# A change to a kernel

A Trainium2 kernel in raw Bass. Each change is traced through the code before it is run; then its result is given, and at the end why.

## The inputs

The reference program's inputs, by name, type and shape:

~~~text
x: float32 [3125, 128]
src: int32 [53125]
dst: int32 [53125]
edge_attr_128: float32 [53125, 128]
edge_attr_64: float32 [53125, 64]
L0_gnn_w1: float32 [320, 128]
L0_gnn_b1: float32 [128]
L0_gnn_w2: float32 [128, 128]
L0_gnn_b2: float32 [128]
L0_gnn_wg: float32 [320, 128]
L0_gnn_bg: float32 [128]
L0_gnn_wu: float32 [256, 128]
L0_gnn_bu: float32 [128]
L1_gnn_W_neigh: float32 [128, 128]
L1_gnn_W_self: float32 [128, 128]
L1_gnn_b_self: float32 [128]
L2_gnn_W1: float32 [128, 128]
L2_gnn_a1s: float32 [128]
L2_gnn_a1d: float32 [128]
L2_gnn_We1: float32 [128, 128]
L2_gnn_ae1: float32 [128]
L2_gnn_b1: float32 [128]
L2_gnn_W2: float32 [128, 128]
L2_gnn_a2s: float32 [128]
L2_gnn_a2d: float32 [128]
L2_gnn_We2: float32 [128, 128]
L2_gnn_ae2: float32 [128]
L2_gnn_b2: float32 [128]
L3_gnn_W_l0: float32 [128, 128]
L3_gnn_b_l0: float32 [128]
L3_gnn_W_r0: float32 [128, 128]
L3_gnn_gamma0: float32 [128]
L3_gnn_beta0: float32 [128]
L3_gnn_W_l1: float32 [128, 128]
L3_gnn_b_l1: float32 [128]
L3_gnn_W_r1: float32 [128, 128]
L3_gnn_gamma1: float32 [128]
L3_gnn_beta1: float32 [128]
~~~

## The kernel

This version passes the check below. Parts that the changes do not touch are left out, as marked.

~~~python
from contextlib import ExitStack, contextmanager, nullcontext
import concourse.bass as bass
from concourse import mybir
ALU = mybir.AluOpType
ACT = mybir.ActivationFunctionType
AX = mybir.AxisListType.X
F32 = mybir.dt.float32
BF16 = mybir.dt.bfloat16
F8 = mybir.dt.float8e4
F16 = mybir.dt.float16
I32 = mybir.dt.int32
P = 128
J = 4
BE = P * J
W = P // 2
LB = 2
UN = 2 * LB
PAIRS = J // 2
WP, WA, WB, OFF = 20, 12, 16, 4
NSB, AT_DENSE = 8, 7
BODY = 8
TICKS = UN * PAIRS
# ... lines 23 to 26 left out
def build_program(nc, a, out):
# ... lines 28 to 31 left out
    NB = -(-E // BE)
# ... lines 33 to 36 left out
    NT = -(-(N + W) // P)
    NODES = NT * P
    FT, FR = N // P, N % P
# ... lines 40 to 47 left out
    def sb(name, shape, dt=F32):
        return ctx.enter_context(nc.sbuf_tensor(name, shape, dt))
    def sem(name):
        return ctx.enter_context(nc.semaphore(name))
# ... lines 52 to 79 left out
    bank = [ctx.enter_context(nc.psum_tensor(f"bank{i}", [P, 512], F32)) for i in range(8)]
    ident = sb("ident", [P, P])
# ... lines 82 to 86 left out
    node = sb("node", [P, 1])
# ... lines 88 to 97 left out
    scratch = sb("scratch", [P, NODES])
# ... lines 99 to 106 left out
    def cut_blocks(sizes, widths, places):
        return [(sum(sizes[:k]), size, widths[k], places[k]) for k, size in enumerate(sizes)]
    SBP, ATP, LEAP, REST = PAIRS * SB_BATCHES, PAIRS * AT_DENSE, NSB - 1, 48
    M_BLOCKS = cut_blocks([SBP] * LEAP + [18, SBP - 18], [416] * LEAP + [292, 136], [0] * (LEAP + 1) + [292])
    A_BLOCKS = cut_blocks([ATP] * LEAP + [ATP // 2] * 2, [232] * LEAP + [120] * 2, [0] * (LEAP + 1) + [120])
    LAST = len(M_BLOCKS)
    M_COLS, A_COLS = [max(at + width for _, _, width, at in blocks) for blocks in (M_BLOCKS, A_BLOCKS)]
    assert max(M_COLS, A_COLS) <= 512 and LAST == len(A_BLOCKS)
    MROW, AROW = [-(-used // 4) * 4 for used in (SBP, ATP)]
    place_m, origin_m = sb("place_m", [1, NSB * MROW], I32), sb("origin_m", [1, LAST], I32)
# ... lines 117 to 122 stand in the diff
    aux_n = sb("aux_n", [P, NT, 4])
    deg = sb("deg", [P, NT])
    pen_f = sb("pen_f", [NB, BE])
    pen_b = sb("pen_b", [NB, BE])
# ... lines 127 to 130 left out
    CHUNK = [slice(t0, t1) for t0, t1 in zip([0] + DONE, DONE)]
    assert len(DONE) == LAST
    FAR = [NB * PAIRS, NSB * ATP, NB * J - 1, NB * PAIRS - 1, 2 * LAST, 2 * LAST, LAST - 1]
    too_far = flat_of(cur)[0:1, 1024:1024 + sum(FAR)]
# ... lines 135 to 169 left out
    def prologue():
        with phase("pro") as (tmp, sem):
            src_s, dst_s = tmp("src_s", [NB, BE], I32), tmp("dst_s", [NB, BE], I32)
            before, after = tmp("before", [NB, 2], I32), tmp("after", [NB, 2], I32)
# ... lines 174 to 179 left out
            high = tmp("high", [P, 1])
# ... lines 181 to 187 left out
            weights, turned, copied = sem("weights"), sem("turned"), sem("copied")
# ... lines 189 to 193 left out
            at = {}
# ... lines 195 to 197 left out
            with nc.Block() as block:
                @block.vector
                def _(dve):
                    def after_(name):
                        dve.wait_ge(v, at[name])
# ... lines 203 to 214 left out
                    dve.memset(before[:, :], -1).then_inc(padded, 1)
# ... lines 216 to 303 left out
                    counted("high", dve.tensor_scalar(high[:, :], part0[:, :], float(W), -float(W), ALU.is_ge, ALU.mult))
# ... lines 305 to 361 left out
                def _(sp):
# ... lines 363 to 381 left out
                    for g in range(NG):
                        rows = slice(cut(g).start * P, cut(g).stop * P)
# ... lines 384 to 389 left out
                def _(act):
                    half = FT // 2 // GROUP * GROUP
# ... lines 392 to 483 left out
    GROUP = 4
    GROUPS = [range(t, min(t + GROUP, NT)) for t in range(0, NT, GROUP)]
    NG = len(GROUPS)
# ... lines 487 to 493 left out
    def reach(engine, s, n):
        if n > 0:
            engine.wait_ge(s, n)
# ... lines 497 to 544 left out
    def update(name):
        with phase(name) as (sb, sem):
            a_made, summed = sem("a_made"), sem("summed")
# ... lines 548 to 553 left out
            with nc.Block() as block:
# ... lines 555 to 576 left out
                def _(dve):
                    link = chain(dve, v)
                    def mean(g):
                        dve.wait_ge(a_made, g + 1)
                        for n, t in enumerate(GROUPS[g]):
                            dve.scalar_tensor_tensor(out=y_sb[:, t, :], in0=bank[g % ZB][:, n * P:(n + 1) * P],
                                                     scalar=rdeg[:, t:t + 1], in1=y_sb[:, t, :],
                                                     op0=ALU.mult, op1=ALU.add).then_inc(summed, 1)
                    def measure(g):
                        dve.wait_ge(summed, tiles_to(g))
# ... lines 587 to 607 left out
    def add_window(dve, seg, b, n, added):
        settle(dve)
        start = dve.value_load(base[0:1, bass.ds(b, 1)], min_val=0, max_val=N)
        to = acc[:, bass.ds(start, W)]
        done(dve, added, n)
        dve.tensor_tensor(to, to, seg, ALU.add).then_inc(added, 1)
    def load_indices(sp, idx, b, u, idx_in):
        sp.dma_start(idx[:, u * LB:(u + 1) * LB, :], src_idx[:, bass.ds(b, LB), :]).then_inc(idx_in[u], 16)
    def loaded_starts(engine, frm, most=N):
        _, values = nc.values_load_multi_w_load_instructions(
# ... lines 618 to 620 left out
    def self_parts(sem, x_from, w_self, w_neigh, b, spare, xT, flip=False, residual=False, w=None):
        weights, flipped = sem("w_loaded"), sem("w_flipped")
        turned, copied, made, taken, joined = sem("x_turned"), sem("x_copied"), sem("self_made"), sem("self_taken"), sem("self_joined")
# ... lines 624 to 629 left out
        def turn_weights(pe):
            if flip:
                pe.wait_ge(weights, 48)
                pe.transpose(spare[:, 0:P], w[:, 0:P], ident[:, :])
                pe.transpose(spare[:, P:2 * P], w[:, P:2 * P], ident[:, :]).then_inc(flipped, 1)
        def turn(pe, g, r=0):
# ... lines 636 to 640 left out
            mm.then_inc(turned, 1)
# ... lines 642 to 645 left out
        def copy(act, g, r=0):
            act.wait_ge(turned, r * NG + g + 1)
            act.copy(xT[:, 0:len(GROUPS[g]) * P], spare[:, 0:len(GROUPS[g]) * P]).then_inc(copied, 1)
# ... lines 649 to 664 left out
        return load, turn_weights, place_weights, turn, copy, multiply, take, [turned, copied, made, taken, joined]
    def gated_pass(w_self, w_neigh, b):
        with phase("gated") as (sb, sem):
            we, w2 = sb("we", [P, 2 * P]), sb("w2", [P, P])
            b2, b2_res = sb("b2", [P, P]), sb("b2_res", [P, P])
            b2_part = sb("b2_part", [P, 3, P], BF16)
            b2_rows = sb("b2_rows", [P, 2, P], BF16)
            ones_b = sb("ones_b", [P, P], BF16)
# ... lines 673 to 679 stand in the diff
            we_g, we_T, ae_c = sb("we_g", [P, 2, P]), sb("we_T", [P, 2, P]), sb("ae_c", [P, 2])
            ae_in, ae_turned, ae_taken, ae_made = [sem(n) for n in ("ae_in", "ae_turned", "ae_taken", "ae_made")]
            rows = sb("rows", [P, TICKS, 2, 2 * P])
            pre, sig = sb("pre", [P, 2, 2, 2 * P]), sb("sig", [P, 4, 2, 2 * P])
            silu, siluT, msg = sb("silu", [P, 2, 2, P]), sb("siluT", [P, 2, 2, P]), sb("msg", [P, 2, 2, P])
# ... lines 685 to 688 left out
            loaded, ready = sem("loaded"), sem("ready")
            ea64_in, ea128_in = [[sem(f"{n}_in{u}") for u in range(UN // LB)] for n in ("ea64", "ea128")]
            relr_in = [sem(f"relr_in{u}") for u in range(UN // LB)]
            q_in = [sem(f"q_in{u}") for u in range(UN)]
            rows_in = [kept_sem(f"gated_rows_in{i}") for i in range(TICKS)]
# ... lines 694 to 712 stand in the diff
                return q // PAIRS, q % PAIRS, q // PAIRS % UN
            def rounds_of(engine):
                return engine.Fori(0, engine.value_load(rounds[0:1, 0:1], min_val=1, max_val=MAX_ROUNDS))
# ... lines 716 to 718 left out
            with nc.Block() as block:
                @block.sync
                def _(sp):
                    clear_spent(sp)
                    for half in (low, high):
                        sp.dma_start(we[half, 0:P], a["L0_gnn_w1"][2 * P:2 * P + DE, :]).then_inc(loaded, 16)
                        sp.dma_start(we[half, P:2 * P], a["L0_gnn_wg"][2 * P:2 * P + DE, :]).then_inc(loaded, 16)
# ... lines 726 to 728 left out
                    def load_edges(b):
                        u = b // LB % (UN // LB)
                        reach(sp, ea_turned, (b + LB - UN) * PAIRS)
                        for to, name, landed in ((ea64, "edge_attr_64", ea64_in[u]), (ea128, "edge_attr_128", ea128_in[u])):
# ... lines 733 to 735 left out
                            else:
                                e0, at = (NB - 1) * BE, (u + 1) * LB - 1
                                sp.dma_start(to[:, u * LB:at, :, :], a[name][e0 - (LB - 1) * BE:e0, :]
# ... lines 739 to 743 left out
                    def load_rel(b):
                        u = b // LB % (UN // LB)
                        reach(sp, hotT_ready, b + LB - UN)
                        for c, half in ((0, high), (1, low)):
                            sp.dma_start(relr[half, u * LB:(u + 1) * LB, :].rearrange("p b e -> p (b e)"),
                                         rel_rows[c:c + 1, b:b + LB, :].rearrange("c b e -> c (b e)")
                                         .broadcast_to([W, LB * BE // 2])).then_inc(relr_in[u], 16)
# ... lines 751 to 758 left out
                    def load_q(b, start):
                        reach(sp, made, (b - UN + 1) * PAIRS)
                        for c, half in ((0, high), (1, low)):
                            sp.dma_start(wide_q[half, b % UN, c, :], q_tab[bass.ds(start, W), :]).then_inc(q_in[b % UN], 16)
                    with rounds_of(sp) as rr:
                        sp.wait_ge(windows, rr * 3 + 3)
                        settle(sp)
                        for b in range(0, NB, LB):
                            if b % (4 * LB) == 0:
                                values = loaded_starts(mybir.EngineType.SP, base[0:1, b:b + 4 * LB])
# ... lines 769 to 774 left out
                            for g in range(LB):
                                load_q(b + g, values[(b + g) % (4 * LB)])
# ... lines 777 to 786 left out
                def _(pool):
                    with rounds_of(pool) as rr:
                        for q in range(NQ):
                            b, k, u = batch(q)
                            reach(pool, pre_ready, q - TICKS + 1)
                            for c in range(2):
                                j = 2 * k + c
                                pool.indirect_dma_start(out=rows[:, q % TICKS, c, :], out_offset=None, in_=p_tab,
                                                        in_offset=bass.IndirectOffsetOnAxis(ap=src_idx[:, b, j:j + 1], axis=0)
                                                        ).then_inc(rows_in[q % TICKS], 16)
                        pool.wait_ge(pre_ready, NQ)
                        next_round(pool, rr)
# ... lines 799 to 805 stand in the diff
                    for l in range(2):
                        mm = pe.transpose(bank[7][:, l * P:(l + 1) * P], we_g[:, l, :], ident[:, :])
                    mm.then_inc(ae_turned, 1)
                    pe.wait_ge(ae_taken, 1)
# ... lines 810 to 813 left out
                    def turn_ea(q):
                        b, k, u = batch(q)
                        if k == 0 and b % LB == 0:
                            for landed in (ea64_in, ea128_in):
                                pe.wait_ge(landed[u // LB], 16 * (b // UN + 1 + (2 if b + LB == NB else 0)))
                        reach(pe, eaT_ready, q)
                        pe.transpose(EAT[:, 0:P], ea64[:, u, 2 * k:2 * k + 2, :].rearrange("p j d -> p (j d)"), ident[:, :])
                        for c in range(2):
                            mm = pe.transpose(EAT[:, (1 + c) * P:(2 + c) * P], ea128[:, u, 2 * k + c, :], ident[:, :])
                        mm.then_inc(ea_turned, 1)
                    def make_pre(q):
                        b, k, u = batch(q)
                        pe.wait_ge(eaT_ready, q + 1)
                        if k == 0:
                            pe.wait_ge(hotT_ready, b + 1)
                            pe.wait_ge(q_in[u], (b // UN + 1) * 32)
                        reach(pe, pre_ready, q - 1)
# ... lines 831 to 834 left out
                    def turn_silu(q):
                        pe.wait_ge(silu_ready, q + 1)
                        reach(pe, sT_ready, q)
                        for c in range(2):
                            pe.transpose(ST[:, c * P:(c + 1) * P], silu[:, q % 2, c, :], ident[:, :])
                        for c in range(2):
                            mm = pe.matmul(ST[:, 2 * (P + c):2 * (P + c) + 2], eaT[:, q % TRN, c, :], ae_v[:, :], start=True, stop=True)
                        mm.then_inc(s_turned, 1)
                    def make_msg(q):
                        pe.wait_ge(sT_ready, q + 1)
                        reach(pe, msg_ready, q)
                        pe.matmul(M[:, 0:2 * P], ones_b[:, :], flat(b2_rows[:, :, :]), start=True, stop=False,
                                  skip_group_check=True)
                        for c in range(2):
                            mm = pe.matmul(M[:, c * P:(c + 1) * P], siluT[:, q % 2, c, :], w2[:, :], start=False,
                                           stop=True, skip_group_check=True)
                        mm.then_inc(m_made, 1)
                    def sum_up(q):
                        b, k, u = batch(q)
# ... lines 854 to 876 stand in the diff
                                make_pre(i - 2)
                            if 0 <= i - 4 < NQ:
                                turn_silu(i - 4)
                            if 0 <= i - 5 < NQ:
# ... lines 881 to 886 stand in the diff
                def _(act):
                    def place_eaT(q):
                        b, k, u = batch(q)
                        act.wait_ge(ea_turned, q + 1)
                        reach(act, made, q - BACK + 1)
                        act.copy(comb[low, u, k, 0, :], EAT[low, 0:P])
                        act.copy(comb[high, u, k, 1, :], EAT[high, 0:P])
                        reach(act, s_turned, q - TRN + 1)
                        act.copy(flat(eaT[:, q % TRN, :, :]), EAT[:, P:3 * P]).then_inc(eaT_ready, 1)
                    def sigmoid(q):
                        act.wait_ge(pre_ready, q + 1)
                        reach(act, msg_ready, q - 3)
                        act.activation(flat(sig[:, q % 4, :, :]), flat(pre[:, q % 2, :, :]), ACT.Sigmoid).then_inc(sig_ready, 1)
                    def copy_siluT(q):
                        act.wait_ge(s_turned, q + 1)
                        reach(act, m_made, q - 1)
# ... lines 903 to 912 stand in the diff
                        act.dma_start(we_g[:, l, :], a[f"L2_gnn_We{l + 1}"]).then_inc(ae_in, 16)
                        act.dma_start(ae_c[:, l:l + 1], a[f"L2_gnn_ae{l + 1}"].rearrange("(p a) -> p a", a=1)).then_inc(ae_in, 16)
                    act.wait_ge(ae_in, 16 * 4)
                    act.wait_ge(ae_turned, 1)
                    act.copy(flat(we_T[:, :, :]), bank[7][:, 0:2 * P]).then_inc(ae_taken, 1)
                    act.wait_ge(ae_made, 1)
                    act.copy(ae_v[:, :], bank[7][:, 2 * P:4 * P:P]).then_inc(ae_taken, 1)
                    with rounds_of(act) as rr:
                        for i in range(NQ + 5):
                            if i - 1 in SELF_AT:
                                copy_self(act, SELF_AT[i - 1])
                            if i < NQ:
                                place_eaT(i)
                            if 0 <= i - 2 < NQ:
# ... lines 927 to 942 stand in the diff
                                        .broadcast_to([W, UN, 2 * P])).then_inc(we_placed, 1)
                    link = chain(dve, split)
                    link(dve.memset(b2_rows[:, :, :], 0.0))
                    link(dve.tensor_copy(b2_part[:, 0, :], b2[:, :]))
                    link(dve.tensor_tensor(b2_res[:, :], b2[:, :], b2_part[:, 0, :], ALU.subtract))
                    link(dve.tensor_copy(b2_part[:, 1, :], b2_res[:, :]))
                    link(dve.tensor_tensor(b2_part[:, 2, :], b2_res[:, :], b2_part[:, 1, :], ALU.subtract))
                    for n in range(3):
# ... lines 951 to 965 stand in the diff
                        reach(dve, looks_kept[g % 2], 32 * (g // 2))
                        dve.tensor_scalar(low_hot[:, g % 2, :], ids[:, g % 2, :], part0[:, 0:1], None, ALU.is_equal, saturate=False).then_inc(looks_made, 1)
                        dve.tensor_tensor(high_mask[:, g % 2, :, :], over(iota0[:, 0:NT], LC),
                                          flat(src_hi[:, g * LG:(g + 1) * LG, :]).rearrange("p (c a) -> p c a", a=1).broadcast_to([P, LC, NT]),
                                          ALU.is_equal).then_inc(looks_made, 1)
                    def add_pre(q):
                        dve.wait_ge(made, q + 1)
                        dve.wait_ge(rows_in[q % TICKS], rr * (32 * (NQ // TICKS)) + 32 * (q // TICKS + 1))
                        reach(dve, sig_ready, q - 1)
                        reach(dve, silu_ready, q - 1)
                        dve.tensor_tensor(flat(pre[:, q % 2, :, :]), PRE[q % 2][:, :], flat(rows[:, q % TICKS, :, :]),
                                          ALU.add).then_inc(pre_ready, 1)
                    def make_silu(q):
                        dve.wait_ge(sig_ready, q + 1)
                        reach(dve, s_turned, q - 1)
                        dve.tensor_tensor(silu[:, q % 2, :, :], pre[:, q % 2, :, 0:P], sig[:, q % 4, :, 0:P],
                                          ALU.mult).then_inc(silu_ready, 1)
                    def make_hot(b):
                        reach(dve, summed, (b - UN + 1) * PAIRS)
                        dve.tensor_tensor(hot[:, b % UN, :, :], over_chunks(iota), rel[:, b, :]
                                          .rearrange("p (j n) -> p j n", n=1).broadcast_to([P, J, W]), ALU.is_equal).then_inc(hot_ready, 1)
                    def gate_msg(q):
                        dve.wait_ge(m_made, q + 1)
                        reach(dve, summed, q - 1)
                        dve.tensor_tensor(msg[:, q % 2, :, :], M[:, 0:2 * P].rearrange("p (c d) -> p c d", c=2),
                                          sig[:, q % 4, :, P:2 * P], ALU.mult).then_inc(msg_ready, 1)
                    def add(b, start):
# ... lines 993 to 1005 stand in the diff
                                add_pre(i - 2)
                            if 0 <= i - 3 < NQ:
                                make_silu(i - 3)
                            if 0 <= i - 4 < NQ and (i - 4) % PAIRS == 0:
                                make_hot((i - 4) // PAIRS)
                            if 0 <= i - 5 < NQ:
                                gate_msg(i - 5)
                            if 0 <= i - 7 < NQ and (i - 7) % PAIRS == PAIRS - 1:
                                b = (i - 7) // PAIRS
                                if b % 8 == 0:
                                    values = loaded_starts(mybir.EngineType.DVE, base[0:1, b:b + 8])
                                add(b, values[b % 8])
# ... lines 1018 to 1023 stand in the diff
    def edge_pass(name, sb, sem, table, rows_at, hot_at, finished, weights=None):
        body = UN
        ITERS = NB // body
        GT = body * PAIRS
        HR = 4
        assert NB % body == 0 and body % LB == 0 and body % HR == 0
        idx = sb("r_idx", [P, body, J], I32)
        rows = rows_at.rearrange("p (n c d) -> p n c d", n=GT, c=2)
        hot = hot_at.rearrange("p (h j n) -> p h j n", h=HR, j=J)
        idx_in = [sem(f"r_idx_in{u}") for u in range(body // LB)]
        rows_in = [kept_sem(f"{name}_r_rows_in{i}") for i in range(GT)]
        windows, ready, plain = sem("r_windows"), sem("r_ready"), sem("r_plain")
        hot_ready, added, summed, used = sem("r_hot_ready"), sem("r_added"), sem("r_summed"), sem("r_rows_used")
        SEG = [bank[0], bank[1]]
# ... lines 1038 to 1067 left out
        def by_pe(pe, R):
            def sum_gathered(rr, it, i):
                done(pe, added, batch_of(rr, it, i) - 1)
                done(pe, hot_ready, batch_of(rr, it, i) + 1)
                for k in range(PAIRS):
                    pe.wait_ge(rows_in[i * PAIRS + k], (rr * ITERS + it + 1) * 32)
                    for c in range(2):
                        j, at = 2 * k + c, i * PAIRS + k
# ... lines 1076 to 1079 left out
                pe.sem_inc(summed, 1)
# ... lines 1081 to 1085 left out
        def by_dve(dve, R):
            def onehots(rr, it, i):
# ... lines 1088 to 1090 left out
                if weights is None:
                    dve.tensor_tensor(to, over_chunks(iota), over_nodes(b), ALU.is_equal).then_inc(hot_ready, 1)
                    return
                dve.tensor_tensor(to, over_chunks(iota), over_nodes(b), ALU.is_equal).then_inc(plain, 1)
                done(dve, plain, batch_of(rr, it, i) + 1)
                by = weights[:, bass.ds(b, 1), :].rearrange("p b (j n) -> p (b j) n", n=1).broadcast_to([P, J, W])
                dve.tensor_tensor(to, to, by, ALU.mult).then_inc(hot_ready, 1)
# ... lines 1098 to 1107 left out
            dve.memset(acc[:, :], 0.0).then_inc(ready, 1)
            start_windows(dve, windows)
            dve.wait_ge(ready, 1)
# ... lines 1111 to 1125 left out
    RING, EARLY = 8, 6
# ... lines 1127 to 1134 left out
    def attention_pass(l, table, rows, rows_in):
        with phase(f"attention{l}") as (sb, sem):
            HB, LR, WR, CR, TB = 4, 4, 3, 4, 3
            hot = scratch[:, 0:HB * J * W].rearrange("p (h j n) -> p h j n", h=HB, j=J)
# ... lines 1139 to 1150 left out
            hot_ready, summed, added, applied = sem("hot_ready"), sem("summed"), sem("added"), sem("applied")
# ... lines 1152 to 1180 left out
            def finished(engine):
                engine.wait_ge(added, ALL)
# ... lines 1183 to 1185 left out
            with nc.Block() as block:
# ... lines 1187 to 1212 left out
                def _(act):
                    def clear(k):
                        first, _, width, at = A_BLOCKS[k]
# ... lines 1216 to 1227 left out
                    for k, (first, size, _, _) in enumerate(A_BLOCKS):
                        for w in range(size):
                            n = first + w
                            if n % ATP == 0:
                                values = loaded_starts(mybir.EngineType.Activation, place_a[0:1, n // ATP * AROW:n // ATP * AROW + ATP], A_COLS - WP)
# ... lines 1233 to 1245 left out
                def _(pe):
# ... lines 1247 to 1253 left out
                    def count(n):
# ... lines 1255 to 1261 left out
                        pe.matmul(to[:, :, OFF:WP], lo[:, n % LR, 1, :], wide_b[:, n % WR, :], start=False, stop=True,
                                  skip_group_check=True).then_inc(counted, 1)
                    def apply(k, tiles):
                        first, size, width, at = A_BLOCKS[k]
# ... lines 1266 to 1298 left out
                def _(dve):
# ... lines 1300 to 1344 left out
                    for k, w, size, n in block_steps(A_BLOCKS):
                        if n is not None and n % ATP == 0:
                            values = loaded_starts(mybir.EngineType.DVE, place_a[0:1, n // ATP * AROW:n // ATP * AROW + ATP], A_COLS - WP)
# ... lines 1348 to 1408 left out
    def mean_build(name, table, x_from, w_self, w_neigh, b):
        with phase(name) as (sb, sem):
# ... lines 1411 to 1423 left out
            added, applied = sem("added"), sem("applied")
            nothing, turned, deg_taken, windows = sem("nothing"), sem("turned"), sem("deg_taken"), sem("windows")
            a_made, summed, sig_ready, gated = sem("a_made"), sem("summed"), sem("sig_ready"), sem("gated")
# ... lines 1427 to 1429 left out
            load_self, _, _, turn_self, copy_self, multiply_self, take_self, self_sems = self_parts(
# ... lines 1431 to 1450 left out
            def finished(engine):
                engine.wait_ge(added, LAST)
            flagged, tabled = sem("flagged"), sem("tabled")
            only_when, fall_sp, fall_pool, fall_pe, fall_dve = edge_pass(
                name, sb, sem, table, flat(h_sb[:, :, :])[:, 0:2 * UN * PAIRS * P], scratch[:, 0:4 * J * W], finished)
            with nc.Block() as block:
# ... lines 1457 to 1485 left out
                def _(act):
                    def clear(k):
                        first, _, width, at = M_BLOCKS[k]
# ... lines 1489 to 1495 left out
                    def copy_counts(n, values):
                        act.wait_ge(counted, n + 1)
                        if opens(M_BLOCKS, n):
                            act.wait_ge(cleared, sum(block[0] <= n for block in M_BLOCKS))
# ... lines 1500 to 1502 left out
                    def sigmoid(g):
                        act.wait_ge(summed, tiles_to(g))
# ... lines 1505 to 1518 left out
                    for n in range(NDD):
                        if n % SBP == 0:
                            values = loaded_starts(mybir.EngineType.Activation, place_m[0:1, n // SBP * MROW:n // SBP * MROW + SBP], M_COLS - WP)
# ... lines 1522 to 1525 left out
                        if n == CLEAR_AT:
                            act.copy(acc[:, :], zero[:, 0:1].broadcast_to([P, NODES])).then_inc(acc_clear, 1)
# ... lines 1528 to 1537 left out
                def _(pe):
                    def count(n):
# ... lines 1540 to 1543 left out
                        if not opening:
                            pe.wait_ge(onto_ready, (n - 1) // PAIRS + 1)
                            pe.matmul(to[:, :, 0], lo[:, (n - 1) % LR, 1, :], onto[:, (n - 1) // PAIRS % XR, (n - 1) % PAIRS, :],
                                      start=True, stop=False, skip_group_check=True)
                        pe.matmul(to[:, :, 0:WA], lo[:, n % LR, 0, :], wide_a[:, n % WR, :], start=opening, stop=False, skip_group_check=True)
                        pe.matmul(to[:, :, OFF:WP], lo[:, n % LR, 1, :], wide_b[:, n % WR, :], start=False, stop=True,
                                  skip_group_check=True).then_inc(counted, 1)
                    def apply(k, parts):
                        first, size, width, at = M_BLOCKS[k]
                        for m in parts:
                            if m == 0:
                                pe.wait_ge(copied, first + size)
                                if k > 1:
                                    pe.wait_ge(added, k - 1)
                                if k == 0:
# ... lines 1559 to 1561 left out
                                    pe.wait_ge(summed, NT)
                            mm = pe.matmul(BANKS_D[k % 2][:, 0:width], xs[:, m // 3, m % 3, :], counts[:, home(first) % TABS, m // 3, at:at + width],
                                           start=(m == 0), stop=(m == 3 * NT - 1), skip_group_check=True)
                            if m == 3 * NT - 1:
                                mm.then_inc(applied, 1)
                    def product(g):
                        reach(pe, summed, tiles_to(g - ZB) if g >= ZB else 0)
# ... lines 1569 to 1575 stand in the diff
                        if n in SELF:
                            turn_self(pe, SELF[n])
                        if n is not None and n - 2 in SELF:
                            multiply_self(pe, SELF[n - 2])
# ... lines 1580 to 1589 left out
                def _(dve):
                    link = chain(dve, v)
                    def make_lo(n):
                        b, k = n // PAIRS, n % PAIRS
                        reach(dve, counted, n - LR + 2)
                        dve.tensor_tensor(lo[:, n % LR, :, :], lo_iota[:, :].rearrange("p (a n) -> p a n", a=1).broadcast_to([P, 2, P]),
                                          src_lo[:, b, 2 * k:2 * k + 2].rearrange("p (j n) -> p j n", n=1).broadcast_to([P, 2, P]),
                                          ALU.is_equal).then_inc(lo_ready, 1)
                    def make_wide(n):
                        b, k = n // PAIRS, n % PAIRS
                        reach(dve, counted, n - WR + 1)
                        dve.tensor_scalar(wide_a[:, n % WR, :], code_iota[:, 0:NT * WA], code[:, b, 2 * k:2 * k + 1], None, ALU.is_equal)
                        dve.tensor_scalar(wide_b[:, n % WR, :], code_iota[:, :], code[:, b, 2 * k + 1:2 * k + 2], None, ALU.is_equal).then_inc(wide_ready, 1)
                    def make_onto(b):
                        reach(dve, counted, PAIRS * (b - XR) + PAIRS + 1)
                        dve.tensor_tensor(onto[:, b % XR, :, :], lo_iota[:, 1:NT + 1].rearrange("p (a n) -> p a n", a=1).broadcast_to([P, PAIRS, NT]),
                                          next_code[:, b, :].rearrange("p (j n) -> p j n", n=1).broadcast_to([P, PAIRS, NT]),
                                          ALU.is_equal).then_inc(onto_ready, 1)
                    def mean(g):
                        dve.wait_ge(a_made, g + 1)
                        for n, t in enumerate(GROUPS[g]):
                            dve.scalar_tensor_tensor(out=y_sb[:, t, :], in0=bank[g % ZB][:, n * P:(n + 1) * P],
                                                     scalar=rdeg[:, t:t + 1], in1=y_sb[:, t, :],
                                                     op0=ALU.mult, op1=ALU.add).then_inc(summed, 1)
# ... lines 1614 to 1620 left out
                    def add_dense(k):
# ... lines 1622 to 1628 left out
                        dve.tensor_tensor(to, to, BANKS_D[k % 2][:, 0:width], ALU.add).then_inc(added, 1)
# ... lines 1630 to 1643 left out
                    dve.wait_ge(turned, 1)
# ... lines 1645 to 1678 left out
                    dve.wait_ge(added, LAST)
# ... lines 1680 to 1683 left out
        stats, both = sb(f"{name}_stats", [P, NT, 6]), sb(f"{name}_both", [P, NT, 2])
# ... lines 1685 to 1710 left out
    def mean_passes():
        with phase("mean3") as (sb, sem):
# ... lines 1713 to 1721 left out
            added, applied, a_made, summed = sem("added"), sem("applied"), sem("a_made"), sem("summed")
# ... lines 1723 to 1727 left out
            load_self, flip_self, place_self, turn_self, copy_self, multiply_self, take_self, self_sems = zip(*selves)
# ... lines 1729 to 1746 left out
            with nc.Block() as block:
# ... lines 1748 to 1787 left out
                def _(act):
# ... lines 1789 to 1794 left out
                    def split(c):
# ... lines 1796 to 1815 left out
                def _(pe):
                    def apply(l, k, parts):
                        _, _, width, at = M_BLOCKS[k]
# ... lines 1819 to 1941 left out
    def turn_aux(pe, k, s):
        for t in range(NT):
            mm = pe.transpose(bank[7][:, t * k:(t + 1) * k], scratch[0:k, t * P:(t + 1) * P], ident[0:k, 0:k])
        mm.then_inc(s, 1)
    def aux_nodes(k):
        return bank[7][:, 0:NT * k].rearrange("p (t k) -> p t k", k=k)
    def attend(l, x_from, table, rows, rows_in, a_s, a_d):
# ... lines 1949 to 1951 left out
        NGR, CH, HR, LB_ = NLG, LC, 9, 4
        with phase(f"attend{l}") as (sb, sem):
            xT, wa = sb("xT", [P, NODES]), sb("wa", [P, H])
            att, wT = sb("att", [P, 2]), sb("wT", [P, P])
            weights, turned, copied = sem("weights"), sem("turned"), sem("copied")
# ... lines 1957 to 1978 left out
            with nc.Block() as block:
# ... lines 1980 to 2019 left out
                def _(pe):
# ... lines 2021 to 2026 left out
                    def turn_carry(n):
                        at = ends[n][2]
# ... lines 2029 to 2112 left out
                def _(dve):
                    link = chain(dve, v)
                    split = chain(dve, parts)
# ... lines 2116 to 2208 left out
    def settle_attention(l, a_s, a_d):
        with phase(f"gat{l}") as (sb, sem):
            m, al, M = sb("m", [P, NT]), sb("al", [P, NT]), sb("M", [P, NT])
            both = sb("both", [P, 2, NT])
            den, bias = sb("den", [P, NT]), sb("bias", [P, P])
            xb = sb("xb", [P, NT, P]) if l == 2 else None
            loaded, v, turned, exp_ready, ready = sem("loaded"), sem("v"), sem("turned"), sem("exp_ready"), sem("ready")
# ... lines 2216 to 2323 left out
    for l in (1, 2):
        with nc.sbuf_tensor(f"ring{l}", [P, RING, J, P], F32) as rows:
# ... lines 2326 to 2353 left out
~~~

## The check

Each version is built for the chip and then run in the instruction-level simulator with its race detector on. The run must end, and the outputs must be finite and agree with the reference within bounds. A version can fail by a data race, a semaphore race, a deadlock, NaN or inf, wrong values, a read of memory that it has not written, or a refusal by the build. The simulator fills memory that was never written with NaN and refuses most reads of bytes that still belong to an earlier tile.

## Change 1, to the kernel above

~~~diff
--- before.py
+++ after.py
@@ -117,6 +117,7 @@
     place_a, origin_a = sb("place_a", [1, NSB * AROW], I32), sb("origin_a", [1, LAST], I32)
     ae_v, ae = sb("ae_v", [P, 2]), sb("ae", [P, 2, NB, J])
     w_tab, w_c = sb("w_tab", [P, NB, J]), sb("w_c", [P, NB, J])
+    rows_of = sb("rows_of", [P, 1])
     same_f, whole = sb("same_f", [NB, BE]), sb("whole", [NB, 1])
     ex, seg_max, ae_e = sb("ex", [NB, BE]), sb("seg_max", [NB, BE]), sb("ae_e", [NB, BE])
     seg_last = sb("seg_last", [P, NT], I32)
@@ -673,7 +674,7 @@
             ea64 = sb("ea64", [P, UN, J, DE])
             relr = sb("relr", [P, UN, BE // 2])
             comb, wide_q = sb("comb", [P, UN, PAIRS, 2, P]), sb("wide_q", [P, UN, 2, 2 * P])
-            hot, hot_b = sb("hot", [P, UN, J, W]), sb("hot_b", [P, UN, J, W], BF16)
+            hot, fold, inside = sb("hot", [P, UN, J, W]), sb("fold", [P, W]), sb("inside", [P, 2, P])
             TRN = 6
             ea128 = flat(h_sb[:, :, :])[:, J * P:J * P + UN * J * P].rearrange("p (b j d) -> p b j d", b=UN, j=J)
             eaT = sb("eaT", [P, TRN, 2, P])
@@ -694,19 +695,22 @@
             windows = sem("windows")
             ea_turned, made, s_turned, m_made, summed = sem("ea_turned"), sem("pre_made"), sem("s_turned"), sem("m_made"), sem("summed")
             eaT_ready, sig_ready, sT_ready = sem("eaT_ready"), sem("sig_ready"), sem("sT_ready")
-            hot_b_ready, split, we_placed = sem("hot_b_ready"), sem("split"), sem("we_placed")
+            deg_made, deg_added, split, we_placed = sem("deg_made"), sem("deg_added"), sem("split"), sem("we_placed")
             pre_ready, silu_ready, msg_ready = sem("pre_ready"), sem("silu_ready"), sem("msg_ready")
             hot_ready, hotT_ready, added = sem("hot_ready"), sem("hotT_ready"), sem("added")
             ended, go = sem("ended"), sem("go")
             load_self, _, _, turn_self, copy_self, multiply_self, take_self, self_sems = self_parts(
                 sem, x_sb, w_self, w_neigh, b, bank[7], flat(cur[:, 0:GROUP, :]))
-            SELF_AT = {16 + 8 * g: g for g in range(NG)}
+            SELF_AT = {19 + 8 * g: g for g in range(NG)}
+            FOLD_AT = {8 * d + 9: d for d in range(NB // UN)}
+            self_taken = self_sems[3]
             per_round = [*self_sems, *ids_in, *looks_kept, looks_made, *ea64_in, *ea128_in, *relr_in, *q_in, ea_turned, made, s_turned, m_made, summed, eaT_ready, sig_ready, sT_ready,
-                         hot_b_ready, pre_ready, silu_ready, msg_ready, hot_ready, hotT_ready, added]
+                         deg_made, deg_added, pre_ready, silu_ready, msg_ready, hot_ready, hotT_ready, added]
             PRE = [bank[0], bank[1]]
             SEG = [bank[2], bank[3]]
             EAT, ST, M = bank[4], bank[5], bank[6]
             low, high = slice(0, W), slice(W, P)
+            DEG, ROWS = bank[7][:, 0:W], 3 * 32 + 1
             NQ = NB * PAIRS
             BACK = UN * PAIRS
             def batch(q):
@@ -799,7 +803,7 @@
                 @block.tensor
                 def _(pe):
                     pe.wait_ge(loaded, 16 * 6)
-                    pe.wait_ge(ready, 3)
+                    pe.wait_ge(ready, 6)
                     pe.wait_ge(split, 5 + 6)
                     pe.wait_ge(we_placed, 2)
                     pe.wait_ge(ae_in, 16 * 4)
@@ -854,23 +858,24 @@
                         pe.wait_ge(msg_ready, q + 1)
                         if k == 0:
                             pe.wait_ge(hot_ready, b + 1)
-                            pe.wait_ge(hot_b_ready, b + 1)
                             reach(pe, added, b - 1)
                         for c in range(2):
                             j = 2 * k + c
-                            pe.matmul(SEG[b % 2][:, 0:W], msg[:, q % 2, c, :], hot[:, u, j, :],
-                                      start=(j == 0), stop=(j == J - 1), skip_group_check=True)
-                        for c in range(2):
-                            j = 2 * k + c
-                            mm = pe.matmul(SEG[b % 2][:, W:2 * W], ones_b[:, :], hot_b[:, u, j, :],
-                                           start=False, stop=(j == J - 1), skip_group_check=True)
+                            mm = pe.matmul(SEG[b % 2][:, 0:W], msg[:, q % 2, c, :], hot[:, u, j, :],
+                                           start=(j == 0), stop=(j == J - 1), skip_group_check=True)
                         mm.then_inc(summed, 1)
+                    def fold_degrees(d):
+                        pe.wait_ge(hotT_ready, (d + 1) * UN)
+                        reach(pe, deg_added, d * UN)
+                        reach(pe, self_taken, sum(i + 5 < 8 * d + 9 for i in SELF_AT))
+                        pe.matmul(DEG, inside[:, d % 2, :], fold[:, :], start=True, stop=True).then_inc(deg_made, 1)
                     with rounds_of(pe) as rr:
                         for i in range(NQ + 6):
                             if i in SELF_AT:
+                                pe.wait_ge(deg_added, UN * sum(at < i for at in FOLD_AT))
                                 turn_self(pe, SELF_AT[i])
-                            if i - 4 in SELF_AT:
-                                multiply_self(pe, SELF_AT[i - 4])
+                            if i - 3 in SELF_AT:
+                                multiply_self(pe, SELF_AT[i - 3])
                             if i < NQ:
                                 turn_ea(i)
                             if 0 <= i - 2 < NQ:
@@ -881,6 +886,8 @@
                                 make_msg(i - 5)
                             if 0 <= i - 6 < NQ:
                                 sum_up(i - 6)
+                            if i in FOLD_AT:
+                                fold_degrees(FOLD_AT[i])
                         pe.wait_ge(summed, NQ)
                         next_round(pe, rr)
                 @block.scalar
@@ -903,10 +910,6 @@
                         b, k, _ = batch(q)
                         act.copy(ae[:, :, b, 2 * k:2 * k + 2], ST[:, 2 * P:2 * P + 4].rearrange("p (c l) -> p l c", l=2))
                         act.copy(flat(siluT[:, q % 2, :, :]), ST[:, 0:2 * P]).then_inc(sT_ready, 1)
-                    def halve_hot(b):
-                        act.wait_ge(hot_ready, b + 1)
-                        reach(act, summed, (b - UN + 1) * PAIRS)
-                        act.copy(hot_b[:, b % UN, :, :], hot[:, b % UN, :, :]).then_inc(hot_b_ready, 1)
                     act.copy(code_iota[:, :], columns)
                     act.copy(lo_iota[:, :], columns[:, 0:P])
                     for l in range(2):
@@ -927,16 +930,17 @@
                                 sigmoid(i - 2)
                             if 0 <= i - 4 < NQ:
                                 copy_siluT(i - 4)
-                            if 0 <= i - 5 < NQ and (i - 5) % PAIRS == 0:
-                                halve_hot((i - 5) // PAIRS)
                         act.wait_ge(sT_ready, NQ)
                         next_round(act, rr)
                 @block.vector
                 def _(dve):
                     start_windows(dve, windows)
                     dve.memset(acc[:, :], 0.0).then_inc(ready, 1)
-                    dve.memset(scratch[0:1, :], 0.0).then_inc(ready, 1)
+                    dve.memset(scratch[0:ROWS, :], 0.0).then_inc(ready, 1)
                     dve.memset(ones_b[:, :], 1.0).then_inc(ready, 1)
+                    dve.memset(inside[:, :, :], 0.0).then_inc(ready, 1)
+                    dve.tensor_tensor(fold[:, :], ident[:, low], ident[:, high], ALU.add).then_inc(ready, 1)
+                    dve.tensor_reduce(rows_of[:, :], ident[:, 0:P:32], AX, ALU.add).then_inc(ready, 1)
                     dve.wait_ge(loaded, 16 * 6)
                     for c, half in ((0, low), (1, high)):
                         dve.tensor_copy(wide_q[half, :, c, :], we[half, :].rearrange("p (a d) -> p a d", a=1)
@@ -951,15 +955,18 @@
                         for c in range(2):
                             dve.tensor_copy(b2_rows[32 * n:32 * n + 1, c, :], b2_part[32 * n:32 * n + 1, n, :]).then_inc(split, 1)
                     dve.wait_ge(windows, 3)
-                    dve.wait_ge(ready, 2)
+                    dve.wait_ge(ready, 4)
                     def place_hotT(b):
                         u = b % UN
                         if b % LB == 0:
                             dve.wait_ge(relr_in[u // LB], (b // UN + 1) * 32)
                         reach(dve, made, (b - UN + 1) * PAIRS)
+                        d = b // UN
+                        if u == 0:
+                            reach(dve, deg_made, d - 1)
                         for c, half in ((0, high), (1, low)):
                             ins = dve.tensor_scalar(comb[half, u, :, c, :], relr[half, u, :].rearrange("n (k p) -> n k p", p=P),
-                                                    node[half, 0:1], None, ALU.is_equal)
+                                                    node[half, 0:1], 0.0, ALU.is_equal, ALU.add, accum_out=inside[half, d % 2, 32 * u:32 * u + 1])
                         ins.then_inc(hotT_ready, 1)
                     def make_looks(g):
                         dve.wait_ge(ids_in[g % 2], 16 * (g // 2 + 1))
@@ -993,13 +1000,20 @@
                         dve.wait_ge(summed, (b + 1) * PAIRS)
                         reach(dve, added, b)
                         to = acc[:, bass.ds(start, W)]
-                        dve.tensor_tensor(to, to, SEG[b % 2][:, 0:W], ALU.add)
-                        to = scratch[0:1, bass.ds(start, W)]
-                        dve.tensor_tensor(to, to, SEG[b % 2][0:1, W:2 * W], ALU.add).then_inc(added, 1)
+                        dve.tensor_tensor(to, to, SEG[b % 2][:, 0:W], ALU.add).then_inc(added, 1)
+                    def add_degrees(b, start):
+                        r = 32 * (b % UN)
+                        dve.wait_ge(deg_made, b // UN + 1)
+                        reach(dve, deg_added, b - UN + 1)
+                        to = scratch[r:r + 1, bass.ds(start, W)]
+                        dve.tensor_tensor(to, to, DEG[r:r + 1, :], ALU.add).then_inc(deg_added, 1)
                     with rounds_of(dve) as rr:
                         for i in range(NQ + 8):
-                            if i - 6 in SELF_AT:
-                                take_self(dve, SELF_AT[i - 6])
+                            if i - 5 in SELF_AT:
+                                take_self(dve, SELF_AT[i - 5])
+                            if i - 1 in FOLD_AT:
+                                for b in range(FOLD_AT[i - 1] * UN, FOLD_AT[i - 1] * UN + UN):
+                                    add_degrees(b, values[b % 8])
                             if i < NQ and i % PAIRS == 0:
                                 place_hotT(i // PAIRS)
                             if 0 <= i - 2 < NQ:
@@ -1018,6 +1032,7 @@
                             if i < NQ and i % (LG * PAIRS) == LG * PAIRS - 2:
                                 make_looks(i // (LG * PAIRS))
                         dve.wait_ge(added, NB)
+                        dve.wait_ge(deg_added, NB)
                         next_windows(dve, windows)
                         dve.wait_ge(windows, rr * 3 + 6)
                         next_round(dve, rr)
@@ -1569,7 +1584,10 @@
                         for n, t in enumerate(GROUPS[g]):
                             mm = pe.matmul(bank[g % ZB][:, n * P:(n + 1) * P], acc[:, t * P:(t + 1) * P], w_n, start=True, stop=True)
                         mm.then_inc(a_made, 1)
-                    turn_aux(pe, 1, turned)
+                    rows = slice(0, 3 * 32 + 1)
+                    for t in range(NT):
+                        mm = pe.matmul(bank[7][:, t:t + 1], scratch[rows, t * P:(t + 1) * P], rows_of[rows, :], start=True, stop=True)
+                    mm.then_inc(turned, 1)
                     for g in range(ZB):
                         product(g)
                     for k, w, size, n in block_steps(M_BLOCKS):
~~~

### Trace

1. Hunks in order.
 - Globals: `rows_of` [P,1].
 - Gated buffers: `hot_b` leaves; `fold` [P,64] and `inside` [P,2,128] arrive.
 - Semaphores: `hot_b_ready` becomes `deg_made` and `deg_added`. `SELF_AT` starts at 19, `FOLD_AT` is 8d+9, and `DEG` is bank 7, columns 0:64.
 - PE: `ready` wait 3 becomes 6; the degree matmuls leave `sum_up`; `fold_degrees` is added; self multiply moves to +3.
 - ACT: `halve_hot` is gone.
 - DVE: four-row scratch clear, `inside`/`fold`/`rows_of` setup, `accum_out` in `place_hotT`, `add_degrees`, take at +5, final `deg_added` wait.
 - `mean_build`: `turn_aux` becomes NT matmuls of 97 scratch rows with `rows_of`.

2. Space: `hot_b` held 4*4*64*2 = 2048 bytes. `fold` takes 256 and `inside` 1024, so the gated phase shrinks by 768, less 4 for `rows_of`. Other phases grow only by the small `rows_of`.

3. Startup counts. DVE increments `ready` for acc, scratch, ones_b, inside, fold and rows_of, six in all, and PE waits for 6. DVE waits for 4 before its loop, which covers acc, scratch and inside. Could a later increment stand in for an earlier one? All six come from one engine, and the Trainium skill's VectorE material describes one in-order queue. `rows_of` is read in a later phase, and PE's wait on 6 lies before the gated phase can end. `ident` is already an operand of this block's first transposes.

4. Arithmetic of the fold. `fold[p,w]` is 1 where p = w or p = w+64. The matmul gives out[m,w] = inside[w,m] + inside[w+64,m]. `place_hotT` writes c=0 counts to the high half and c=1 counts to the low half, both at column 32u. The output row 32u is therefore the whole count for block 4d+u, both parities added. The other columns stay at the memset zero. `comb` is unchanged, and the sum runs over both k and p, 256 edges. The products are small integers times one, exact in fp32. The source is `relr` rather than `rel`; the lines that build both are left out, but `comb` and `hot` already depend on these two describing the same edges.

5. `accum_out` writes [64,1] fp32 in SBUF on the same half as its input, with one `node` pointer scalar. The c=0 instruction carries no increment; the c=1 instruction behind it does, on the same in-order engine, so `hotT_ready` covers both. PE waits `hotT_ready >= (d+1)*4`: 4 for d=0, 8 for d=1, NB for the last.

6. Is `inside[:, d % 2]` overwritten while a fold reads it? At u=0 DVE waits `deg_made >= d-1`. For d=2 that is 1, so fold 0 is finished; for d=3 it is 2. The other slot serves the fold still running. In a new round every fold of the old round is behind `deg_added >= NB`. Safe.

7. Bank 7 sharing. Self work turns at 19, copies at 20, multiplies at 22 and is taken at 24; the next turn is 27. Folds stand at 9, 17, 25, 33, and their adds at DVE trips 10, 18, 26, 34.
 - Turn at 19 waits `deg_added >= 4*2 = 8`: folds 9 and 17 have been read.
 - Fold at 25 waits `self_taken >= 1`, because 19+5 < 25. Index 3 of `[turned, copied, made, taken, joined]` is `taken`. How much `take` adds per group is left out; the companion sequence uses one increment per group (`r * NG + g + 1` on `turned`).
 - Turn at 27 waits for 12: folds 9, 17 and 25.
 Fold d also waits `deg_added >= 4d`, so the preceding DEG is read before it is overwritten. A matmul meeting a DVE read in this bank would be a collision by the Trainium skill's PSUM page, and these waits exclude it.

8. The startup use of bank 7: ACT copies `ae_v` from it before its loop. PE reaches fold 9 after `make_pre` waits `eaT_ready`, which ACT raises after that copy. ScalarE is strict FIFO, so the copy is done.

9. `add_degrees` addresses. At DVE trip 10, blocks 0..3 use values loaded at trip 8. At 18, blocks 4..7 use the same eight, and the next load is at 24. At 26, blocks 8..11 use the trip-24 values, and 34 uses 12..15 before the load at 40. Indices `b % 8` match. Row r = 0, 32, 64, 96 is the same in scratch and DEG, a legal quadrant start, with just one PSUM input.

10. Scratch hazards on DVE. Block b and block b-4 share a row. The wait is `deg_added >= b-3`, meaning blocks 0..b-4 have completed. For b=4 it is 1, for b=7 it is 4. Blocks 0..3 follow the memset by `ready >= 4`. Dynamic overlaps between different blocks of one group fall on different rows. No stale read is left.

11. Deadlock question. Fold at PE trip 25 needs `hotT_ready` 12, raised at DVE trip 22, and take at DVE trip 24's head. DVE trip 23 needs PE work only up to trip 23 (`gate_msg(18)` needs `make_msg` at PE 23). PE trip 27 needs DVE trip 26's head, whose `deg_made >= 3` comes from PE trip 25. DVE at trip 8d waits fold d-2 at PE 8d-7. Every edge points to an earlier trip. The last fold is at 8(NB/4-1)+9 = NQ+1, inside range(NQ+6), and its add is at NQ+2, inside NQ+8. The last self position depends on NG.

12. Removed blocks. `halve_hot` took with it ACT waits on `hot_ready` and `summed`. ACT's remaining writes include these guarded directly: `comb` by `made`, `eaT` by `s_turned`, `sig` by `msg_ready`, `siluT` by `m_made`. PE keeps `hot_ready` for `hot`, and `make_hot` keeps `summed`. In `sum_up`, j=0 starts the segment and no other group shares SEG. `mm` is the last pair member. `add` now has one instruction with the increment, and `reach(added, b)` orders acc.

13. Round ends. `deg_made` and `deg_added` are in `per_round`. DVE waits `deg_added >= NB`, and DVE's last add met `deg_made = NB/4`. PE's own waits on both precede its `next_round`. No waiter remains at a clear.

14. `mean_build`: lhsT [97,128] and rhs [97,1] share partitions 0..96, output [128,1] at bank 7 column t. `rows_of` is 1 at 0, 32, 64, 96, since `ident[:, 0:P:32]` has four columns. Rows between are zeroed by the 97-row memset, so no NaN enters the product. The result is the sum of the four partial degree rows, in the same columns as the former transpose. `start=True` per column clears bits only, and nothing accumulates later. The fallback's scratch use begins on the other side of `turned`, by the printed `dve.wait_ge(turned, 1)`.

15. Weighing: no fault appears in the printed lines. The riskiest new access is the fold matmul into bank 7 between self groups, closed by `reach(pe, self_taken, ...)` together with `pe.wait_ge(deg_added, ...)` before each turn. The residual doubt lies in the left-out `take` increment and the accumulator form of `tensor_scalar`. The forecast is a pass.

Verdict before the run: it passes the check (chance of passing: 77 in 100).

### Result

The version passed the check. It also gave the right result on a Trainium2 chip.

## Why change 1 passed

A near version failed with a data race:

~~~text
PsumBankConflict: PSUM bank conflict (core 0): Activation READ(bank5) and the earlier PE WRITE(bank5) both use PSUM bank 5, partitions 0-31, and nothing orders them: the earlier instruction is PE instruction #200 and engine Activation is only synchronized with PE instructions through #194.
Prior Instruction I-3679 :  PE Matmult wait:S[gated_hotT_ready]>=4 out=[dt.float32@bank5_set+384:[[512, 128], [1, 64]]] in=[dt.float32@gated_fold_set:[[64, 128], [1, 64]], dt.float32@gated_inside_set:[[256, 128], [1, 128]]] start_tensor_calc=True stop_tensor_calc=True tile_size=(128, 128) tile_position=(0, 0)  update:S[gated_deg_made]++1
[cut]
~~~

From that version to this one (the hunks that bear on the fault; 3 others are left out):

~~~diff
--- before.py
+++ after.py
@@ -866,11 +868,13 @@
                         pe.wait_ge(hotT_ready, (d + 1) * UN)
                         reach(pe, deg_added, d * UN)
+                        reach(pe, self_taken, sum(i + 5 < 8 * d + 9 for i in SELF_AT))
                         pe.matmul(DEG, inside[:, d % 2, :], fold[:, :], start=True, stop=True).then_inc(deg_made, 1)
                     with rounds_of(pe) as rr:
                         for i in range(NQ + 6):
                             if i in SELF_AT:
+                                pe.wait_ge(deg_added, UN * sum(at < i for at in FOLD_AT))
                                 turn_self(pe, SELF_AT[i])
-                            if i - 4 in SELF_AT:
-                                multiply_self(pe, SELF_AT[i - 4])
+                            if i - 3 in SELF_AT:
+                                multiply_self(pe, SELF_AT[i - 3])
                             if i < NQ:
                                 turn_ea(i)
@@ -1006,6 +1010,9 @@
                     with rounds_of(dve) as rr:
                         for i in range(NQ + 8):
-                            if i - 6 in SELF_AT:
-                                take_self(dve, SELF_AT[i - 6])
+                            if i - 5 in SELF_AT:
+                                take_self(dve, SELF_AT[i - 5])
+                            if i - 1 in FOLD_AT:
+                                for b in range(FOLD_AT[i - 1] * UN, FOLD_AT[i - 1] * UN + UN):
+                                    add_degrees(b, values[b % 8])
                             if i < NQ and i % PAIRS == 0:
                                 place_hotT(i // PAIRS)
@@ -1023,10 +1030,6 @@
                                     values = loaded_starts(mybir.EngineType.DVE, base[0:1, b:b + 8])
                                 add(b, values[b % 8])
-                                if b >= 1:
-                                    add_degrees(b - 1, before)
-                                before = values[b % 8]
                             if i < NQ and i % (LG * PAIRS) == LG * PAIRS - 2:
                                 make_looks(i // (LG * PAIRS))
-                        add_degrees(NB - 1, before)
                         dve.wait_ge(added, NB)
                         dve.wait_ge(deg_added, NB)
~~~

The place most easily broken is the PSUM bank that receives the fold. By the message, the near version's fold wrote bank 5, the bank of `ST`, columns 384 to 447; its `DEG` line is among the hunks left out. `copy_siluT` reads columns 0 to 259 of that bank. The message shows fold 0 (`hotT_ready` at 4, output at bank5+384) as PE #200, while Activation is synchronized only through #194. The reader is likely `copy_siluT(5)`: at trip 9 PE issues `turn_silu(5)` and then the fold, and `act.wait_ge(s_turned, q + 1)` covers only the former. The count fits: three matmuls of `make_msg(4)` and two of `sum_up(3)` stand between #194 and #200. Disjoint columns do not help: by the message and the PSUM skill page, two engines must be ordered by bank and quadrant.

Here `DEG` is `bank[7][:, 0:W]`, which is free between self groups. Before a fold, `reach(pe, self_taken, ...)` waits for earlier groups to be taken (1 for the fold at 25, since 19 + 5 < 25). It reaches ACT's copy through the self chain, partly on lines left out. Before a turn, `pe.wait_ge(deg_added, ...)` waits for the DVE reads of earlier folds: 8 at trip 19, 12 at trip 27. `reach(pe, deg_added, d * UN)` keeps one fold from overwriting the previous one. The simulator pass and the separate correct chip run agree with this.

The trace in hindsight. The forecast was right. Step 7 decided it, by tracing both directions of the bank 7 handover.

Step 1, "four-row scratch clear": `ROWS` is 3 * 32 + 1 = 97 rows, as step 14 has it. Step 11, "Every edge points to an earlier trip": `gate_msg(18)` at DVE trip 23 needs `make_msg(18)` at PE trip 23, the same trip; no cycle follows. Step 13, "PE's own waits on both": the printed PE code waits on `deg_added` and only increments `deg_made`.

The increments in `take_self` (steps 7 and 15) and the fallback's order in step 14 rested on left-out lines. The pass supports the increments for the runs made, along with the builder's acceptance of `accum_out`.

To carry over. When a small matmul result is moved into a PSUM bank that other work uses, list every engine that touches that bank, whatever its columns, and find a wait in each direction: before the new write, and before the bank's next use.
